# A change to a kernel

A Trainium2 kernel in Tile for eight cores. Each change is traced through the code before it is run; then its result is given, and at the end why.

## The inputs

From the reference program:

~~~python
kernel_name = 'mk_seq_preln_d1_jaxref_r8_94be7d'
_drawn_inputs = setup_float32
def setup_float32(seed: int=0):
    np.random.seed(seed)
    _w = jnp.asarray
    def _L0_attn_setup():
        import jax, jax.numpy as jnp
        import numpy as np
        D_MODEL = 128
        NUM_HEADS = 16
        DEPTH = D_MODEL // NUM_HEADS
        def _split_heads(t, B, S):
            return t.reshape(B, S, NUM_HEADS, DEPTH).transpose(0, 2, 1, 3)
        key = jax.random.key(0)
        ks = jax.random.split(key, 5)
        B, S = (2, 256)
        scale = 1.0 / np.sqrt(D_MODEL)
        return {'x': jax.random.normal(ks[0], (B, S, D_MODEL), dtype=jnp.float32), 'wq': jax.random.normal(ks[1], (D_MODEL, D_MODEL), dtype=jnp.float32) * scale, 'wk': jax.random.normal(ks[2], (D_MODEL, D_MODEL), dtype=jnp.float32) * scale, 'wv': jax.random.normal(ks[3], (D_MODEL, D_MODEL), dtype=jnp.float32) * scale, 'wo': jax.random.normal(ks[4], (D_MODEL, D_MODEL), dtype=jnp.float32) * scale, 'bo': jnp.zeros((D_MODEL,), dtype=jnp.float32)}
    _L0_attn_in = _L0_attn_setup()
    def _L0_ffn_setup():
        import jax, jax.numpy as jnp
        import numpy as np
        TOP_K = 2
        def _mlp(x, w_fc, w_proj):
            return jnp.square(jax.nn.relu(x @ w_fc.T)) @ w_proj.T
        key = jax.random.key(0)
        ks = jax.random.split(key, 6)
        B, S, D, E = (4, 256, 128, 8)
        d_ff = 4 * D
        x = jax.random.normal(ks[0], (B, S, D), dtype=jnp.float32)
        router_w = jax.random.normal(ks[1], (E, D), dtype=jnp.float32) * 0.02
        w_fc = jax.random.normal(ks[2], (E, d_ff, D), dtype=jnp.float32) * 0.02
        w_proj = jax.random.normal(ks[3], (E, D, d_ff), dtype=jnp.float32) * 0.02
        shared_fc = jax.random.normal(ks[4], (d_ff, D), dtype=jnp.float32) * 0.02
        shared_proj = jax.random.normal(ks[5], (D, d_ff), dtype=jnp.float32) * 0.02
        return {'x': x, 'router_w': router_w, 'w_fc': w_fc, 'w_proj': w_proj, 'shared_fc': shared_fc, 'shared_proj': shared_proj}
    _L0_ffn_in = _L0_ffn_setup()
    _d = {'L0_attn_x': _L0_attn_in['x'], 'L0_attn_wq': _L0_attn_in['wq'], 'L0_attn_wk': _L0_attn_in['wk'], 'L0_attn_wv': _L0_attn_in['wv'], 'L0_attn_wo': _L0_attn_in['wo'], 'L0_attn_bo': _L0_attn_in['bo'], 'L0_ffn_router_w': _L0_ffn_in['router_w'], 'L0_ffn_w_fc': _L0_ffn_in['w_fc'], 'L0_ffn_w_proj': _L0_ffn_in['w_proj'], 'L0_ffn_shared_fc': _L0_ffn_in['shared_fc'], 'L0_ffn_shared_proj': _L0_ffn_in['shared_proj']}
    _x0 = _d['L0_attn_x']
    _d['L0_attn_x'] = jax.random.normal(jax.random.fold_in(jax.random.key(0), 1), (32, 256, 128), dtype=_x0.dtype)
    del _x0
    return _d
def setup_float32(seed=0):
    import zlib
    import numpy as np
    out = dict(_drawn_inputs(seed))
    spreads = {'L0_attn_bo': (0.0, 0.1)}
    factors = {'L0_ffn_router_w': 3.234, 'L0_ffn_w_fc': 3.116, 'L0_ffn_w_proj': 2.854}
    for name, (base, spread) in spreads.items():
        noise = np.random.default_rng([zlib.crc32(name.encode()), seed]).standard_normal(out[name].shape)
        drawn = base * np.exp(spread * noise) if base else spread * noise
        out[name] = jnp.asarray(drawn.astype(out[name].dtype))
    for name, factor in factors.items():
        out[name] = (out[name] * factor).astype(out[name].dtype)
    return out
def setup_inputs():
    return {k: jnp.asarray(v).astype(jnp.bfloat16) for k, v in setup_float32(0).items()}
~~~

## The kernel

This version passes the check below.

~~~python
from concourse import bass, mybir
from concourse.masks import make_identity
BF = mybir.dt.bfloat16
F32 = mybir.dt.float32
ACTF = mybir.ActivationFunctionType
ALU = mybir.AluOpType
AX = mybir.AxisListType
NB = 4
D = 128
E = 8
SCALE = 1.0 / (8.0 ** 0.5)
def input_shard_spec():
    return {"L0_attn_x": (("core_a", "core_b", "hbm"), None, None)}
def kernel(tc, ins, outs):
    nc = tc.nc
    x, out = ins["L0_attn_x"], outs[0]
    with (
        tc.sbuf_pool(name="const", bufs=1) as cp,
        tc.sbuf_pool(name="work", bufs=2) as wp,
        tc.sbuf_pool(name="hid", bufs=4) as hp,
        tc.psum_pool(name="big", bufs=3) as pb,
        tc.psum_pool(name="acc", bufs=1) as pa,
        tc.tile_pool(name="dram", bufs=2, space=bass.MemoryType.DRAM) as dp,
    ):
        nc.scalar.preload_act_table_set("natural_log_exp_and_others")
        x_sb = cp.tile([128, NB, 2, D], BF, name="x_sb")
        wts = {}
        for n in ("wq", "wk", "wv", "wo"):
            wts[n] = cp.tile([D, D], BF, name=n)
        bo_b = cp.tile([128, D], BF, name="bo_b")
        rw = cp.tile([E, D], BF, name="rw")
        fc_nat = cp.tile([128, E + 1, 4, D], BF, name="fc_nat")
        pj_nat = cp.tile([128, E + 1, 512], BF, name="pj_nat")
        def ldw(eng, n):
            eng.dma_start(out=wts[n][:], in_=ins["L0_attn_" + n][:, :])
        nc.sync.dma_start(out=x_sb[:, 0], in_=x[0].rearrange("(p t) d -> p t d", t=2))
        ldw(nc.scalar, "wk")
        ldw(nc.sync, "wq")
        ldw(nc.scalar, "wv")
        for b in range(1, NB):
            nc.sync.dma_start(out=x_sb[:, b], in_=x[b].rearrange("(p t) d -> p t d", t=2))
        nc.gpsimd.dma_start(out=rw[:], in_=ins["L0_ffn_router_w"][:, :])
        nc.gpsimd.dma_start(out=bo_b[:], in_=ins["L0_attn_bo"][None, :].to_broadcast([128, D]))
        ldw(nc.gpsimd, "wo")
        nc.sync.dma_start(out=fc_nat[:, E], in_=ins["L0_ffn_shared_fc"].rearrange("(p c) d -> p c d", c=4))
        nc.sync.dma_start(out=pj_nat[:, E], in_=ins["L0_ffn_shared_proj"][:, :])
        for e in range(0, E, 2):
            nc.sync.dma_start(out=fc_nat[:, e:e + 2], in_=ins["L0_ffn_w_fc"][e:e + 2].rearrange("e (p c) d -> p e c d", c=4))
            nc.sync.dma_start(out=pj_nat[:, e:e + 2], in_=ins["L0_ffn_w_proj"][e:e + 2].rearrange("e d f -> d e f"))
        ident = cp.tile([128, 128], BF, name="ident")
        make_identity(nc, ident[:])
        eps = cp.tile([128, 1], F32, name="eps")
        nc.gpsimd.memset(eps[:], 1e-5)
        wqp = cp.tile([128, 2, 2, 128], BF, name="wqp")
        wkp = cp.tile([128, 2, 128], BF, name="wkp")
        nc.gpsimd.memset(wqp[:], 0.0)
        nc.gpsimd.memset(wkp[:], 0.0)
        wq4 = wts["wq"][:].rearrange("p (T g j d) -> p T g j d", T=2, g=4, j=2)
        wk4 = wts["wk"][:].rearrange("p (T gj d) -> p T gj d", T=2, d=8)
        wqp4 = wqp[:].rearrange("p T j (g jj d) -> p T j g jj d", g=4, jj=2)
        for j in range(2):
            nc.vector.tensor_copy(out=wqp4[:, :, j, :, j, 0:8], in_=wq4[:, :, :, j, :])
        nc.vector.tensor_copy(out=wkp[:].rearrange("p T (gj d) -> p T gj d", d=16)[:, :, :, 0:8], in_=wk4)
        kb_row = cp.tile([1, 128], BF, name="kb_row")
        nc.gpsimd.memset(kb_row[:], 0.0)
        nc.gpsimd.memset(kb_row[:].rearrange("p (a c) -> p a c", c=16)[:, :, 8:9], 1.0)
        ones_r = cp.tile([1, 512], BF, name="ones_r")
        nc.gpsimd.memset(ones_r[:], 1.0)
        vm = cp.tile([128, NB, 2, 16, 32], BF, name="vm")
        nc.gpsimd.memset(vm[:], 0.0)
        onesm = cp.tile([128, 16, 32], BF, name="onesm")
        nc.gpsimd.memset(onesm[:], 0.0)
        for j in range(4):
            nc.gpsimd.memset(onesm[:].rearrange("p (g j) c -> p g j c", j=4)[:, :, j, 8 * j:8 * j + 8], 1.0)
        rps = pb.tile([128, 1024], F32, tag="big", name="rps")
        rpv = rps[:].bitcast(BF)
        nc.tensor.transpose(rpv[:, 0:E], rw[:], ident[0:E, 0:E])
        rwT = cp.tile([D, E], BF, name="rwT")
        nc.vector.tensor_copy(out=rwT[:], in_=rpv[:, 0:E])
        xb = cp.tile([128, NB, 2, D], F32, name="xb")
        for b in range(NB):
            for t in range(2):
                nc.gpsimd.tensor_add(out=xb[:, b, t], in0=x_sb[:, b, t], in1=bo_b[:])
        xnT = cp.tile([128, NB, 2, 128], BF, name="xnT")
        kT = cp.tile([128, 2, NB * 256], BF, name="kT")
        qT = cp.tile([128, 2, 2, NB * 256], BF, name="qT")
        fpT = cp.tile([128, E + 1, 2, 4, 128], BF, name="fpT")
        fcT, pjT = fpT[:, :, 0], fpT[:, :, 1]
        every = cp.tile([128, 8, NB * 2 * D], BF, name="every")
        def layernorm(src, dst, nt, tag):
            st = wp.tile([128, nt, 6], F32, tag=tag + "st", name="st")
            mv = wp.tile([128, nt, 2], F32, tag=tag + "mv", name="mv")
            for t in range(nt):
                nc.vector.bn_stats(out=st[:, t], in_=src[:, t])
                nc.vector.bn_aggr(out=mv[:, t], in_=st[:, t])
            rs = wp.tile([128, nt], F32, tag=tag + "rs", name="rs")
            nc.scalar.activation(out=rs[:], in_=mv[:, :, 1], func=ACTF.Ln, bias=eps[:])
            nc.scalar.activation(out=rs[:], in_=rs[:], func=ACTF.Exp, scale=-0.5)
            for t in range(nt):
                nc.vector.tensor_scalar(out=dst[:, t], in0=src[:, t], scalar1=mv[:, t, 0:1], scalar2=rs[:, t:t + 1],
                                        op0=ALU.subtract, op1=ALU.mult)
        def prologue(b):
            act = nc.scalar.copy if b == 0 else nc.vector.tensor_copy
            xn = wp.tile([128, 2, D], BF, tag="xn", name="xn")
            layernorm(x_sb[:, b], xn, 2, "l1")
            pp = pb.tile([128, 2, 512], F32, tag="big", name="pp")
            tpv = pp[:, 0].bitcast(BF)
            for t in range(2):
                nc.tensor.transpose(tpv[:, t * 128:(t + 1) * 128], xn[:, t], ident[:])
            xT = xnT[:, b].rearrange("p t n -> p (t n)")
            nc.vector.tensor_copy(out=xT, in_=tpv[:, 0:256])
            sl = slice(256 * b, 256 * b + 256)
            kp = pb.tile([128, 2, 2, 256], F32, tag="big", name="kp")
            for T in range(2):
                nc.tensor.matmul(kp[:, 0, T], lhsT=wkp[:, T], rhs=xT, start=True, stop=False, skip_group_check=True)
                nc.tensor.matmul(kp[:, 0, T], lhsT=kb_row[:], rhs=ones_r[:, 0:256], start=False, stop=True, skip_group_check=True)
            nc.vector.tensor_copy(out=kT[:, :, sl], in_=kp[:, 0])
            qp = pb.tile([128, 2, 2, 256], F32, tag="big", name="qp")
            for T in range(2):
                for j in range(2):
                    nc.tensor.matmul(qp[:, T, j], lhsT=wqp[:, T, j], rhs=xT, start=True, stop=True)
            act(out=qT[:, :, :, sl], in_=qp[:])
            for t in range(2):
                nc.tensor.matmul(kp[:, 1, 0, t * 128:(t + 1) * 128], lhsT=xT[:, t * 128:(t + 1) * 128], rhs=wts["wv"][:], start=True, stop=True)
            for t in range(2):
                vsrc = kp[:, 1, 0, t * 128:(t + 1) * 128].rearrange("p (g j d) -> p g j d", g=4, j=4)
                vd = vm[:, b, t]
                vd = bass.AP(tensor=vd.tensor, offset=vd.offset, ap=[vd.ap[0], [128, 4], [40, 4], [1, 8]])
                nc.vector.tensor_copy(out=vd, in_=vsrc)
        def weights(e):
            tp = pb.tile([128, 1024], F32, tag="big", name="tpw")
            tpv = tp[:].bitcast(BF)
            for c in range(4):
                nc.tensor.transpose(tpv[:, c * 128:(c + 1) * 128], fc_nat[:, e, c], ident[:])
            pv = pj_nat[:, e].rearrange("p (f c) -> p c f", c=4)
            for c in range(4):
                nc.tensor.transpose(tpv[:, 512 + c * 128:512 + (c + 1) * 128], pv[:, c], ident[:])
            nc.vector.tensor_copy(out=fpT[:, e], in_=tpv[:, 0:1024].rearrange("p (a c f) -> p a c f", a=2, c=4))
        P_tiles = {}
        def att_scores(b, i):
            kt, T, gp = i // 4, (i // 2) % 2, i % 2
            if i == 0:
                P_tiles[b] = wp.tile([128, 2, 16, 256], BF, tag="P", name="P")
            sp = pb.tile([128, 2, 2, 256], F32, tag="big", name="sp")
            kv = kT[:, T].rearrange("p (b n t) -> p b t n", b=NB, t=2)
            for gg in range(2):
                g = 2 * gp + gg
                r = slice(32 * g, 32 * g + 32)
                nc.tensor.matmul(sp[:, gg], lhsT=kT[r, T, b * 256 + kt * 128:b * 256 + kt * 128 + 128],
                                 rhs=qT[r, T, :, b * 256:(b + 1) * 256], start=True, stop=True, tile_position=(32 * g, 0))
            h0 = 8 * T + 4 * gp
            nc.scalar.activation(out=P_tiles[b][:, kt, h0:h0 + 4].rearrange("p h q -> p (h q)"),
                                 in_=sp[:].rearrange("p g j q -> p (g j q)"), func=ACTF.Exp, scale=SCALE)
        x1s = {}
        def att_out(b):
            P = P_tiles[b]
            nd = pa.tile([128, 2, 256], F32, tag="m", name="nd")
            for w in range(2):
                for j in range(4):
                    for kt in range(2):
                        for g in range(4):
                            h = 4 * g + j
                            lhs = vm[:, b, kt, h] if w == 0 else onesm[:, h]
                            nc.tensor.matmul(nd[32 * g:32 * g + 32, w], lhsT=lhs, rhs=P[:, kt, h],
                                             start=(j == 0 and kt == 0), stop=(j == 3 and kt == 1),
                                             tile_position=(0, 32 * g), skip_group_check=True)
            rec = wp.tile([128, 256], F32, tag="rec", name="rec")
            nc.scalar.activation(out=rec[:], in_=nd[:, 1], func=ACTF.Ln)
            nc.scalar.activation(out=rec[:], in_=rec[:], func=ACTF.Exp, scale=-1.0)
            cT = wp.tile([128, 256], BF, tag="cT", name="cT")
            nc.vector.tensor_mul(out=cT[:], in0=nd[:, 0], in1=rec[:])
            op = pa.tile([128, 512], F32, tag="m", name="op")
            for t in range(2):
                nc.tensor.matmul(op[:, t * 128:(t + 1) * 128], lhsT=cT[:, t * 128:(t + 1) * 128], rhs=wts["wo"][:], start=True, stop=True)
            x1 = wp.tile([128, 2, D], F32, tag="x1", name="x1", bufs=3)
            nc.vector.tensor_add(out=x1[:], in0=op[:, 0:256].rearrange("p (t d) -> p t d", t=2), in1=xb[:, b])
            x1s[b] = x1
        ffn_in = {}
        x2s = {}
        def ffn_prep(b):
            x1 = x1s[b]
            xn = wp.tile([128, 2, D], BF, tag="xn2", name="xn2")
            layernorm(x1, xn, 2, "l2")
            tp = pa.tile([128, 512], F32, tag="m", name="tp2")
            tpv = tp[:].bitcast(BF)
            for t in range(2):
                nc.tensor.transpose(tpv[:, t * 128:(t + 1) * 128], xn[:, t], ident[:])
            x2T = wp.tile([128, 2, 128], BF, tag="x2T", name="x2T")
            nc.vector.tensor_copy(out=x2T[:], in_=tpv[:, 0:256].rearrange("p (t n) -> p t n", t=2))
            lp = pa.tile([128, 512], F32, tag="m", name="lp")
            lg = lp[:, 0:16].rearrange("p (t e) -> p t e", t=2)
            for t in range(2):
                nc.tensor.matmul(lg[:, t], lhsT=x2T[:, t], rhs=rwT[:], start=True, stop=True)
            m8 = wp.tile([128, 2, E], F32, tag="m8", name="m8")
            for t in range(2):
                nc.vector.max(out=m8[:, t], in_=lg[:, t])
            dl = wp.tile([128, 2, E], F32, tag="dl", name="dl")
            nc.vector.tensor_sub(out=dl[:], in0=lg, in1=m8[:, :, 0:1].to_broadcast([128, 2, E]))
            mk = wp.tile([128, 2, E], F32, tag="mk", name="mk")
            nc.vector.tensor_tensor(out=mk[:], in0=lg, in1=m8[:, :, 1:2].to_broadcast([128, 2, E]), op=ALU.is_ge)
            ex = wp.tile([128, 2, 2, E], F32, tag="ex", name="ex")
            nc.scalar.activation(out=ex[:, 0], in_=dl[:], func=ACTF.Exp)
            nc.vector.tensor_mul(out=ex[:, 1], in0=mk[:], in1=ex[:, 0])
            zs = wp.tile([128, 2, 2], F32, tag="zs", name="zs")
            nc.vector.reduce_sum(out=zs[:], in_=ex[:], axis=AX.X)
            dn = wp.tile([128, 2], F32, tag="dn", name="dn")
            nc.vector.scalar_tensor_tensor(out=dn[:], in0=zs[:, 0], scalar=1e-9, in1=zs[:, 1], op0=ALU.mult, op1=ALU.max)
            nc.scalar.activation(out=dn[:], in_=dn[:], func=ACTF.Ln)
            nc.vector.tensor_sub(out=dl[:], in0=dl[:], in1=dn[:].unsqueeze(2).to_broadcast([128, 2, E]))
            nc.scalar.activation(out=dl[:], in_=dl[:], func=ACTF.Exp, scale=0.5)
            sq = wp.tile([128, 2, E], BF, tag="sq", name="sq")
            nc.vector.tensor_mul(out=sq[:], in0=dl[:], in1=mk[:])
            sp = pa.tile([128, 512], F32, tag="m", name="sqp")
            spv = sp[:].bitcast(BF)
            nc.tensor.transpose(spv[0:16, 0:128], sq[:].rearrange("p t e -> p (t e)"), ident[:])
            sqT = wp.tile([16, 128], BF, tag="sqT", name="sqT")
            nc.vector.tensor_copy(out=sqT[:], in_=spv[0:16, 0:128])
            sqd = dp.tile([16, 128], BF, tag="sqd", name="sqd")
            nc.sync.dma_start(out=sqd[:], in_=sqT[:])
            bc = wp.tile([128, 2, E, 128], BF, tag="bc", name="bc")
            nc.sync.dma_start(out=bc[:].rearrange("p t e n -> p (t e n)"),
                              in_=sqd[:].rearrange("r n -> (r n)").unsqueeze(0).to_broadcast([128, 2048]))
            xsT = wp.tile([128, 2, E + 1, 128], BF, tag="xsT", name="xsT")
            for t in range(2):
                nc.vector.tensor_mul(out=xsT[:, t, 0:E], in0=x2T[:, t:t + 1].to_broadcast([128, E, 128]), in1=bc[:, t])
            x2s[b] = x2T
            yp = pa.tile([128, 2, D], F32, tag="yp", name="yp")
            ffn_in[b] = (xsT, yp)
        def ffn_expert(b, i, e):
            xsT, yp = ffn_in[b]
            hps = pb.tile([128, 4, 256], F32, tag="big", name="hps")
            for c in range(4):
                nc.tensor.matmul(hps[:, c], lhsT=fcT[:, e, c], rhs=(x2s[b][:] if e == E else xsT[:, :, e]), start=True, stop=True)
            hr = hp.tile([128, 4, 256], BF, tag="hr", name="hr")
            hs = hp.tile([128, 4, 256], BF, tag="hs", name="hs")
            if i % 2 == 0 or b >= 2 and i % 3 != 0:
                nc.scalar.activation(out=hr[:], in_=hps[:], func=ACTF.Relu)
            else:
                nc.vector.tensor_scalar_max(out=hr[:], in0=hps[:], scalar1=0.0)
            if i % 2 == 1:
                nc.gpsimd.tensor_mul(out=hs[:], in0=hr[:], in1=hr[:])
            else:
                nc.vector.tensor_mul(out=hs[:], in0=hr[:], in1=hr[:])
            for c in range(4):
                for t in range(2):
                    nc.tensor.matmul(yp[:, t], lhsT=hs[:, c, t * 128:(t + 1) * 128], rhs=pjT[:, e, c],
                                     start=(i == 0 and c == 0 and t == 0), stop=(i == E and c == 3),
                                     skip_group_check=True)
        yo = cp.tile([128, NB, 2, D], BF, name="yo")
        def ffn_out(b):
            xsT, yp = ffn_in[b]
            nc.vector.tensor_add(out=yo[:, b], in0=yp[:], in1=x1s[b][:])
        order = [E] + list(range(E))
        prologue(0)
        for i in range(8):
            att_scores(0, i)
            if i < 3:
                prologue(i + 1)
            elif i < 8:
                weights(order[i - 3])
        for s in range(1, NB + 2):
            if s <= NB:
                att_out(s - 1)
                ffn_prep(s - 1)
            for i in range(E + 1):
                if s < NB and i < 8:
                    att_scores(s, i)
                if s == 1 and i < 4:
                    weights(order[i + 5])
                if s >= 2:
                    ffn_expert(s - 2, i, order[i])
            if s >= 2:
                ffn_out(s - 2)
        with tc.collective(replica_groups=[list(range(8))], shared_outs=[every[:]], sems=1) as cc:
            (recv,) = cc.sems
            src = yo[:].rearrange("p b t d -> p (b t d)")
            cc.remote_dma_broadcast_einops(every[:], src, remote_sem=recv, repeat="R p f -> S p R f")
            cc.wait_inc(recv, 16, acquire=[every[:]])
        ov = out[:, :, :].rearrange("(r b) (p t) d -> p r b (t d)", r=8, t=2)
        ev = every[:].rearrange("p r (b f) -> p r b f", b=NB)
        for r in range(8):
            (nc.sync if r % 2 else nc.scalar).dma_start(out=ov[:, r], in_=ev[:, r])
~~~

## The check

Each version is built for the chip and then run in the instruction-level simulator with its race detector on. The run must end, and the outputs must be finite and agree with the reference within bounds. A version can fail by a data race, a semaphore race, a deadlock, NaN or inf, wrong values, a read of memory that it has not written, or a refusal by the build. The simulator fills memory that was never written with NaN and refuses most reads of bytes that still belong to an earlier tile. Tile gives a tile its slot at its first write; tiles of one tag take their slots in the order in which the code first writes them, while other ready work may be reordered; a deadlock over slots is found when the kernel is built.

## Change 1, to the kernel above

~~~diff
--- before.py
+++ after.py
@@ -1,4 +1,5 @@
 from concourse import bass, mybir
+from concourse.libnrt import PhysicalAddress, get_dma_mask_from_physical, logical_to_physical_core_id
 from concourse.masks import make_identity
 BF = mybir.dt.bfloat16
 F32 = mybir.dt.float32
@@ -10,7 +11,28 @@
 E = 8
 SCALE = 1.0 / (8.0 ** 0.5)
 def input_shard_spec():
-    return {"L0_attn_x": (("core_a", "core_b", "hbm"), None, None)}
+    cores = ("core_a", "core_b", "hbm")
+    return {
+        "L0_attn_x": (cores, None, None),
+        "L0_ffn_w_fc": (cores, None, None),
+        "L0_ffn_w_proj": (cores, None, None),
+    }
+def _rank0_sends(tc, cc, dst, src, sem):
+    for arm in tc.SwitchCoreId([mybir.EngineType.Pool], n=128):
+        me = arm.logical % 8
+        base = arm.logical - me
+        root = _phys(base)
+        if me:
+            cc.remote_dma(dst[:, me], src, remote_sem=sem, pid=root.pnc, routing_id=root.rid,
+                          dma_engine_mask=_mask(arm.logical, base))
+        else:
+            total = sum(bin(_mask(base + r, base)).count("1") for r in range(1, 8))
+            cc.wait_entry_barrier(synchronizes=[dst[:]])
+            cc.wait_inc(sem, total, acquire=[dst[:]])
+def _phys(logical):
+    return PhysicalAddress.from_phys(logical_to_physical_core_id(logical))
+def _mask(src, dst):
+    return get_dma_mask_from_physical(logical_to_physical_core_id(src), logical_to_physical_core_id(dst))
 def kernel(tc, ins, outs):
     nc = tc.nc
     x, out = ins["L0_attn_x"], outs[0]
@@ -29,8 +51,8 @@
             wts[n] = cp.tile([D, D], BF, name=n)
         bo_b = cp.tile([128, D], BF, name="bo_b")
         rw = cp.tile([E, D], BF, name="rw")
-        fc_nat = cp.tile([128, E + 1, 4, D], BF, name="fc_nat")
-        pj_nat = cp.tile([128, E + 1, 512], BF, name="pj_nat")
+        fc_nat = cp.tile([128, 2, 4, D], BF, name="fc_nat")
+        pj_nat = cp.tile([128, 2, 512], BF, name="pj_nat")
         def ldw(eng, n):
             eng.dma_start(out=wts[n][:], in_=ins["L0_attn_" + n][:, :])
         nc.sync.dma_start(out=x_sb[:, 0], in_=x[0].rearrange("(p t) d -> p t d", t=2))
@@ -42,11 +64,10 @@
         nc.gpsimd.dma_start(out=rw[:], in_=ins["L0_ffn_router_w"][:, :])
         nc.gpsimd.dma_start(out=bo_b[:], in_=ins["L0_attn_bo"][None, :].to_broadcast([128, D]))
         ldw(nc.gpsimd, "wo")
-        nc.sync.dma_start(out=fc_nat[:, E], in_=ins["L0_ffn_shared_fc"].rearrange("(p c) d -> p c d", c=4))
-        nc.sync.dma_start(out=pj_nat[:, E], in_=ins["L0_ffn_shared_proj"][:, :])
-        for e in range(0, E, 2):
-            nc.sync.dma_start(out=fc_nat[:, e:e + 2], in_=ins["L0_ffn_w_fc"][e:e + 2].rearrange("e (p c) d -> p e c d", c=4))
-            nc.sync.dma_start(out=pj_nat[:, e:e + 2], in_=ins["L0_ffn_w_proj"][e:e + 2].rearrange("e d f -> d e f"))
+        nc.sync.dma_start(out=fc_nat[:, 0], in_=ins["L0_ffn_w_fc"][0].rearrange("(p c) d -> p c d", c=4))
+        nc.sync.dma_start(out=pj_nat[:, 0], in_=ins["L0_ffn_w_proj"][0])
+        nc.sync.dma_start(out=fc_nat[:, 1], in_=ins["L0_ffn_shared_fc"].rearrange("(p c) d -> p c d", c=4))
+        nc.sync.dma_start(out=pj_nat[:, 1], in_=ins["L0_ffn_shared_proj"][:, :])
         ident = cp.tile([128, 128], BF, name="ident")
         make_identity(nc, ident[:])
         eps = cp.tile([128, 1], F32, name="eps")
@@ -84,9 +105,13 @@
         xnT = cp.tile([128, NB, 2, 128], BF, name="xnT")
         kT = cp.tile([128, 2, NB * 256], BF, name="kT")
         qT = cp.tile([128, 2, 2, NB * 256], BF, name="qT")
-        fpT = cp.tile([128, E + 1, 2, 4, 128], BF, name="fpT")
-        fcT, pjT = fpT[:, :, 0], fpT[:, :, 1]
-        every = cp.tile([128, 8, NB * 2 * D], BF, name="every")
+        wmine = cp.tile([128, 2, 1024], BF, name="wmine")
+        wall = cp.tile([128, 8, 1024], BF, name="wall")
+        def fcT(e, c):
+            return (wmine[:, 1] if e == E else wall[:, e])[:, c * 128:(c + 1) * 128]
+        def pjT(e, c):
+            return (wmine[:, 1] if e == E else wall[:, e])[:, 512 + c * 128:512 + (c + 1) * 128]
+        every = [cp.tile([128, 8, 2 * D], BF, name=f"every{b}") for b in range(NB)]
         def layernorm(src, dst, nt, tag):
             st = wp.tile([128, nt, 6], F32, tag=tag + "st", name="st")
             mv = wp.tile([128, nt, 2], F32, tag=tag + "mv", name="mv")
@@ -135,7 +160,7 @@
             pv = pj_nat[:, e].rearrange("p (f c) -> p c f", c=4)
             for c in range(4):
                 nc.tensor.transpose(tpv[:, 512 + c * 128:512 + (c + 1) * 128], pv[:, c], ident[:])
-            nc.vector.tensor_copy(out=fpT[:, e], in_=tpv[:, 0:1024].rearrange("p (a c f) -> p a c f", a=2, c=4))
+            nc.vector.tensor_copy(out=wmine[:, e], in_=tpv[:, 0:1024])
         P_tiles = {}
         def att_scores(b, i):
             kt, T, gp = i // 4, (i // 2) % 2, i % 2
@@ -230,7 +255,7 @@
             xsT, yp = ffn_in[b]
             hps = pb.tile([128, 4, 256], F32, tag="big", name="hps")
             for c in range(4):
-                nc.tensor.matmul(hps[:, c], lhsT=fcT[:, e, c], rhs=(x2s[b][:] if e == E else xsT[:, :, e]), start=True, stop=True)
+                nc.tensor.matmul(hps[:, c], lhsT=fcT(e, c), rhs=(x2s[b][:] if e == E else xsT[:, :, e]), start=True, stop=True)
             hr = hp.tile([128, 4, 256], BF, tag="hr", name="hr")
             hs = hp.tile([128, 4, 256], BF, tag="hs", name="hs")
             if i % 2 == 0 or b >= 2 and i % 3 != 0:
@@ -241,9 +266,14 @@
                 nc.gpsimd.tensor_mul(out=hs[:], in0=hr[:], in1=hr[:])
             else:
                 nc.vector.tensor_mul(out=hs[:], in0=hr[:], in1=hr[:])
+            hss[b, i] = hs
+        hss = {}
+        def ffn_y(b, i, e):
+            yp = ffn_in[b][1]
+            hs = hss[b, i]
             for c in range(4):
                 for t in range(2):
-                    nc.tensor.matmul(yp[:, t], lhsT=hs[:, c, t * 128:(t + 1) * 128], rhs=pjT[:, e, c],
+                    nc.tensor.matmul(yp[:, t], lhsT=hs[:, c, t * 128:(t + 1) * 128], rhs=pjT(e, c),
                                      start=(i == 0 and c == 0 and t == 0), stop=(i == E and c == 3),
                                      skip_group_check=True)
         yo = cp.tile([128, NB, 2, D], BF, name="yo")
@@ -251,32 +281,50 @@
             xsT, yp = ffn_in[b]
             nc.vector.tensor_add(out=yo[:, b], in0=yp[:], in1=x1s[b][:])
         order = [E] + list(range(E))
+        def sends(b):
+            _rank0_sends(tc, cc, every[b], yo[:, b].rearrange("p t d -> p (t d)"), cc.sems[b])
+            nc.vector.tensor_copy(out=every[b][:, 0], in_=yo[:, b].rearrange("p t d -> p (t d)"))
+            ov = out[:, :, :].rearrange("(r b) (p t) d -> b p r (t d)", r=8, t=2)
+            (nc.sync if b % 2 else nc.scalar).dma_start(out=ov[b], in_=every[b][:])
+        warm = cp.tile([128, 512], BF, name="warm")
+        nc.vector.memset(warm[:], 0.0)
+        wps = pa.tile([128, 512], F32, tag="m", name="wps")
+        for _ in range(7):
+            nc.tensor.matmul(wps[:], lhsT=warm[:, 0:128], rhs=warm[:], start=True, stop=True)
         prologue(0)
-        for i in range(8):
-            att_scores(0, i)
-            if i < 3:
-                prologue(i + 1)
-            elif i < 8:
-                weights(order[i - 3])
-        for s in range(1, NB + 2):
-            if s <= NB:
-                att_out(s - 1)
-                ffn_prep(s - 1)
-            for i in range(E + 1):
-                if s < NB and i < 8:
-                    att_scores(s, i)
-                if s == 1 and i < 4:
-                    weights(order[i + 5])
-                if s >= 2:
-                    ffn_expert(s - 2, i, order[i])
-            if s >= 2:
-                ffn_out(s - 2)
-        with tc.collective(replica_groups=[list(range(8))], shared_outs=[every[:]], sems=1) as cc:
-            (recv,) = cc.sems
-            src = yo[:].rearrange("p b t d -> p (b t d)")
-            cc.remote_dma_broadcast_einops(every[:], src, remote_sem=recv, repeat="R p f -> S p R f")
-            cc.wait_inc(recv, 16, acquire=[every[:]])
-        ov = out[:, :, :].rearrange("(r b) (p t) d -> p r b (t d)", r=8, t=2)
-        ev = every[:].rearrange("p r (b f) -> p r b f", b=NB)
-        for r in range(8):
-            (nc.sync if r % 2 else nc.scalar).dma_start(out=ov[:, r], in_=ev[:, r])
+        weights(0)
+        with tc.collective(replica_groups=[list(range(8))], shared_outs=[wall[:]], sems=1) as cw:
+            inc = cw.remote_dma_broadcast_einops(wall[:], wmine[:, 0], remote_sem=cw.sems[0], repeat="R p f -> S p R f")
+            cw.wait_inc(cw.sems[0], inc, acquire=[wall[:]])
+        ev = []
+        for b in range(NB):
+            ev.append((8 * (b + 1) - 0.5, "B", b, 0))
+            for i in range(8):
+                ev.append((8 * b + i, "A", b, i))
+            for i in range(9):
+                p = 8 * (b + 1) + 8 + i * 8 / 9
+                ev.append((p, "C", b, i))
+                ev.append((p + 2.1, "Y", b, i))
+            ev.append((p + 2.2, "O", b, 0))
+        for i in range(3):
+            ev.append((i + 0.3, "P", i + 1, 0))
+        ev.append((4.3, "W", 1, 0))
+        ev.sort()
+        with tc.collective(replica_groups=[list(range(8))], shared_outs=[every[b][:] for b in range(NB)], sems=NB) as cc:
+            for _, k, b, i in ev:
+                if k == "A":
+                    att_scores(b, i)
+                elif k == "B":
+                    att_out(b)
+                    ffn_prep(b)
+                elif k == "C":
+                    ffn_expert(b, i, order[i])
+                elif k == "Y":
+                    ffn_y(b, i, order[i])
+                elif k == "O":
+                    ffn_out(b)
+                    sends(b)
+                elif k == "P":
+                    prologue(b)
+                elif k == "W":
+                    weights(b)
~~~

### Trace

1. Hunks in order.
   - Import of libnrt helpers.
   - `input_shard_spec`: `L0_ffn_w_fc` and `L0_ffn_w_proj` become sharded on dim 0.
   - New `_rank0_sends`, `_phys`, `_mask`: per-core arms on Pool, one remote DMA into `dst[:, me]`, one wait on `sem`.
   - `fc_nat`, `pj_nat`: E+1 slots become 2, with four loads.
   - `fpT` becomes `wmine` [128,2,1024] plus `wall` [128,8,1024]; `every` becomes four tiles [128,8,256].
   - `weights` writes `wmine[:, e]`.
   - `ffn_expert` is split; `hs` is kept in `hss`, and `ffn_y` does the second matmul.
   - `sends(b)`: remote sends, a copy into slot 0, an output DMA.
   - `warm`/`wps`: seven matmuls in tag "m".
   - The main loop becomes a sorted event list; the collectives become `cw` (one semaphore) and `cc` (four).

2. Shards. `w_fc` is (8,512,128), so each core sees (1,512,128), and `ins["L0_ffn_w_fc"][0]` is its only expert. `"(p c) d -> p c d"` gives [128,4,128], which fits `fc_nat[:, 0]`. `w_proj[0]` is [128,512] and fits `pj_nat[:, 0]`. Slot 1 holds the shared expert. The shapes close.

3. Weight layout. `weights(0)` transposes the fc chunks into columns 0:512 and the proj chunks into 512:1024 of one PSUM tile, and copies all 1024 to `wmine[:, 0]`. `fcT(e,c)` reads `c * 128` and `pjT` reads `512 + c * 128`, the same order. For `e == E` both read `wmine[:, 1]`, written by `weights(1)` at event 4.3. Its first use is "C" of b=0 at 8+8=16. Writer precedes reader in the code.

4. Weight gather. Is `wall` written before `fcT(0, c)`? `remote_dma_broadcast_einops(wall[:], wmine[:, 0], ...)` uses the same `"R p f -> S p R f"` as the earlier output gather: rank R fills slot R with 1024 columns. The wait takes the returned `inc` with `acquire=[wall[:]]`. The earlier code used the constant 16 for the same call form; the returned value replaces that constant, although its number is not printed. `weights(1)` touches only `wmine[:, 1]`, so the source is not overwritten. Expert order is slot e = rank e = shard e.

5. Does the early Pool wait form a cycle? Before it Pool does memsets and `xb` adds. Each core's send needs its own loads, `ident`, transposes and one copy, none of which needs `wall`. No cycle appears.

6. PSUM. "big" has 3 slots of 4 KiB, 6 banks; "m" and "yp" take one bank each, 8 in all. `wps` is 512 fp32, one bank of tag "m", and its writes end before `nd`. `warm` is memset before it is read. The matmul operands are bf16 in SBUF. This closes.

7. Event times. For b=0: A at 0..7, B at 7.5, C at 16, 16.89, ..., 23.11, Y at 18.1, ..., 25.21, O at 25.31. For b=3: A at 24..31, B at 31.5, C at 40..47.11, O at 49.31. P for b=1,2,3 comes at 0.3, 1.3, 2.3, before A(1,0) at 8.

8. Slots under these times.
   - `P`, bufs 2: A(2,0) at 16 reuses P(0), last read in B(0) at 7.5.
   - `xsT`, bufs 2: B(2) at 23.5 writes xsT(2) over xsT(0), last read by C(0,8) at 23.11. It closes by 0.39, and the reader stands first in the code.
   - `x1`, bufs 3: B(3) at 31.5 reuses x1(0), last read by O(0) at 25.31.
   - `x2T`, bufs 2: last read of b=0 is inside C(0,8), where `xsT` is the operand, and earlier at C(0,0); B(2) is later.

9. `hs`, bufs 4: C(0,0) 16, C(0,1) 16.89, C(0,2) 17.78, Y(0,0) 18.1, C(0,3) 18.67. Three are live before the first is released, so there is no slot deadlock. At a batch seam, C(1,0) at 24 and C(1,1) at 24.89 interleave with Y(0,7) at 24.32 and Y(0,8) at 25.21; at most three are live.

10. `yp`, one slot: though declared in `ffn_prep`, it is first written in `ffn_y(b, 0)`. Y(1,0) is at 26.1, O(0) at 25.31, so the reader of the old tile comes first. `start` is set only on the first matmul at i=0, c=0, t=0. The Trainium skill, in PSUM, says this clears the bank's written-bits, so t=1 then overwrites and later trips add. The sums are unchanged.

11. Semaphores of the outputs. Batch b uses its own `cc.sems[b]`. Rank 0 waits for the sum of mask bits over r=1..7, and each sender passes the same `_mask(arm.logical, base)`. The arithmetic agrees if each engine posts one; the internals of `remote_dma` are not printed. Four separate semaphores keep batches apart. The Pool wait on rank 0 blocks its later `tensor_mul` work, but the senders need nothing from those results, so no ring of waits forms.

12. Root's `every[b]`. Slots 1..7 come from the remote writes, acquired by `acquire=[dst[:]]`; slot 0 from `tensor_copy(out=every[b][:, 0], ...)`. The output view `"(r b) (p t) d -> b p r (t d)"` at b is [128,8,256], matching the tile, and r·4+b is the right sequence. Rank 0 has complete values.

13. Who writes slots 1..7 on ranks 1..7? On rank 3 the arm with `me`=3 executes `cc.remote_dma(dst[:, me], src, ..., pid=root.pnc, ...)`, whose destination is on the root. The only local write is the copy into slot 0. Yet `dma_start(out=ov[b], in_=every[b][:])` stands outside the arms, so rank 3 reads all eight slots. Seven of them, 7·256 bf16 per partition, were never written there by any core.

14. Does anything give rank 3 those bytes? `shared_outs` names the tiles but the printed code moves no data through it. The earlier broadcast reached every rank; the new send reaches only the root. Thus ranks 1..7 put NaN fill into 28 of their 32 output sequences, and their own rows land at sequence b, rank 0's place. Which cores' outputs the check compares is not printed; a check of rank 0 alone would see right values.

15. Weighing. Weight gather, slots, PSUM and event order close. The one fault is the unwritten `every[b][:, 1:8]` on seven cores, certain on every schedule. It would surface as NaN in those cores' outputs, since the DMA only copies the fill. The result turns on whether outputs other than the root's count. If they do not, the riskiest access is the root's read of `every[b]`, closed by `acquire=[dst[:]]`. The forecast is NaN, with real doubt because the rank-0-only exchange leaves rank 0 correct.

Verdict before the run: it produces NaN or inf (chance of passing: 45 in 100).

### Result

The version read memory that it had not written, or went out of bounds.

~~~text
concourse.bass_interp.WorkerFailure: Worker process crashed during simulation: 2 (exit code 1), 4 (exit code 1), 5 (exit code 1), 7 (exit code 1)
Worker 2 raised RuntimeError: Attempt to read data for sbuf tensor every0_180 (id: 30) accessed memory that's partially uninitialized
(The other workers' errors are in this exception's `raised`, and on stderr.)
~~~

## Trying a fix

Step 13 found it. Worker 2's "every0_180" is `every[0]`: only slot 0 was filled locally, while `dma_start(out=ov[b], in_=every[b][:])` reads all eight. The exited workers 2, 4, 5, 7 fit. The repair delivers every rank's slot to each core, for all four batches.

~~~diff
--- before.py
+++ after.py
@@ -283,6 +283,6 @@
         order = [E] + list(range(E))
         def sends(b):
-            _rank0_sends(tc, cc, every[b], yo[:, b].rearrange("p t d -> p (t d)"), cc.sems[b])
-            nc.vector.tensor_copy(out=every[b][:, 0], in_=yo[:, b].rearrange("p t d -> p (t d)"))
+            inc = cc.remote_dma_broadcast_einops(every[b][:], yo[:, b].rearrange("p t d -> p (t d)"), remote_sem=cc.sems[b], repeat="R p f -> S p R f")
+            cc.wait_inc(cc.sems[b], inc, acquire=[every[b][:]])
             ov = out[:, :, :].rearrange("(r b) (p t) d -> b p r (t d)", r=8, t=2)
             (nc.sync if b % 2 else nc.scalar).dma_start(out=ov[b], in_=every[b][:])
~~~

Each of eight cores pushes its batch into slot R of every core, so all eight slots of `every[b]` are written before the store, which the acquire holds for the full count of 16. Dropping the copy keeps sender 0's rows in slot 0. Sharded weights and per-batch exchange stay. The new risk is four broadcasts in one collective among other work, or a race that the crash hid; the call form itself already passed. Chance of passing: 74 in 100.

The patched version passed the check.

The pass confirms that with all eight slots delivered no unwritten read remains; it does not show which cores' outputs are compared, and the patched version was not run on a chip. The patch cures the fault. It gives up the root-only exchange: every core now receives every batch, and on each core the output DMA of a batch waits for that batch's full count. The sharded weights and the per-batch exchange stay. `_rank0_sends`, `_phys`, `_mask` and their import are left unused and could be removed.

## Why change 1 failed

The rule comes from the check and the message: a `dma_start`'s read of unwritten SBUF bytes is refused, on whichever core it happens. Before the change `remote_dma_broadcast_einops(every[:], ...)` filled all slots on every core, and `acquire=[every[:]]` held the output reads until the pushes had landed. After it, `cc.remote_dma(dst[:, me], ...)` writes only the root's tile, while every core still stores all eight slots. By the code, a chip would copy whatever bytes the unwritten slots held into the outputs of cores other than the root and leave the root's result right (not run).

The trace in hindsight. The trace reached the real cause, but its forecast was not right: it named NaN, and the result was a refused read. Step 13 decided it by asking who writes slots 1 to 7 on ranks 1 to 7.

Step 14, "put NaN fill into 28 of their 32 output sequences", and step 15, "It would surface as NaN", are false: the read stopped the worker first. Step 11, "The Pool wait on rank 0 blocks its later `tensor_mul` work", is false of the wait for the sum: `wait_inc` executes nothing by default. Step 8, "last read of b=0 is inside C(0,8)", is false for `x2T`: the last read is C(0,0).

Step 15, "The result turns on whether outputs other than the root's count", is false too: the refused read stops the worker whichever outputs are compared. Step 14's doubt over which outputs count stays open, since the patched version fills them on every core.

To carry over. When a broadcast to all cores becomes a send to one root, check every read of the gathered tile that the other cores still run, and ask on each of them who writes the slots it covers; the simulator refuses an unwritten slot at a DMA's read, before its NaN fill can reach an output.
